# A change to a kernel

A Trainium2 kernel in raw Bass. Each change is traced through the code before it is run; then its result is given, and at the end why.

## The inputs

From the reference program:

~~~python
kernel_name = 'mk_flamingo_gated_d2_seqx_r8_2b9ef7'
~~~

The reference program's inputs, by name, type and shape:

~~~text
x: float32 [2, 512, 128]
ctx_1024: float32 [2, 77, 128]
mask_BxS2_bk0: bool [2, 77]
g_xattn: float32 [2]
g_ffn: float32 [2]
L0_xattn_Wq: float32 [128, 128]
L0_xattn_Wk: float32 [64, 128]
L0_xattn_Wv: float32 [128, 128]
L0_xattn_Wo: float32 [128, 128]
L0_xattn_lambda_q1: float32 [64]
L0_xattn_lambda_k1: float32 [64]
L0_xattn_lambda_q2: float32 [64]
L0_xattn_lambda_k2: float32 [64]
L0_ffn_Wr: float32 [128, 8]
L0_ffn_br: float32 [8]
L0_ffn_W1: float32 [8, 128, 512]
L0_ffn_b1: float32 [8, 512]
L0_ffn_W2: float32 [8, 512, 128]
L0_ffn_b2: float32 [8, 128]
L1_xattn_Wq: float32 [128, 1024]
L1_xattn_Wkv: float32 [128, 2048]
L1_xattn_Wo: float32 [1024, 128]
L1_xattn_bo: float32 [128]
L1_ffn_clip_x: float32 [1]
L1_ffn_clip_down: float32 [1]
L1_ffn_w_gate: float32 [352, 128]
L1_ffn_w_up: float32 [352, 128]
L1_ffn_w_down: float32 [128, 352]
~~~

## The kernel

This version passes the check below. Parts that the changes do not touch are left out, as marked.

~~~python
import math
from contextlib import ExitStack
import concourse.bass as bass
from concourse import mybir
F32 = mybir.dt.float32
F32R = mybir.dt.float32r
BF16 = mybir.dt.bfloat16
U8 = mybir.dt.uint8
ALU = mybir.AluOpType
ACT = mybir.ActivationFunctionType
AX = mybir.AxisListType.X
P = 128
B, N, D = 2, 512, 128
S = 77
T = B * N
NTILE = T // P
HD = D // 2
E, F = 8, 512
FT = F // P
H1, DH = 16, 64
INNER = H1 * DH
NI = INNER // P
HS = H1 * S
NB = -(-HS // P)
I = 352
IT = 3
ILAST = I - 2 * P
LAMBDA_INIT = 0.8 - 0.6 * math.exp(-0.3 * 12)
EPS = 1e-5
TOP_P = 0.8
QMAX = 127.0
MAGIC = 1.5 * 2.0 ** 23
NEG = -3.4028234663852886e38
CH_T0 = [0, 2, 5]
CH_NT = [2, 3, 3]
CAUSAL = S - N + 1
assert (N // P - 1) * P - 1 + CAUSAL <= 0, "rows before the last tile see no context token"
HG = [(0, 6), (6, 6), (12, 4)]
G3 = [(0, 3), (3, 3), (6, 2)]
EARLY = dict(ctxT=B * S, wkT2=2 * HD, wvT=D, woT=D, wq=D)
LATE = dict(b1T=E * FT, b2T=E, wr=E, gsc=6, br=E, bo=D, lam=4 * HD)
def ranges(widths):
    at, found = 0, {}
    for name, w in widths.items():
        found[name] = (at, at + w)
        at += w
    return found, at
def build(nc, x, early, late, mask, l1w_in, ffnw_in, experts, out):
    st = ExitStack()
    with st:
        def sb(name, shape, dt=F32):
            return st.enter_context(nc.sbuf_tensor(name, shape, dt))
        def sem(name):
            return st.enter_context(nc.semaphore(name))
        ps = st.enter_context(nc.psum_tensor("ps", [P, 8, 512], F32))
        gates_dram = nc.dram_tensor("gates_dram", (E, T), F32).ap()
        ident = sb("ident", [P, P])
# ... lines 58 to 63 left out
        def of(t, at, name):
            return t[:, at[name][0]:at[name][1]]
# ... lines 66 to 68 left out
        gth = sb("gth", [P, 6])
# ... lines 70 to 85 left out
        VV = sb("VV", [S, B, 2, D])
# ... lines 87 to 104 left out
        G = sb("G", [P, 2, T])
# ... lines 106 to 123 left out
        VOT = sb("VOT", [P, B, H1 * S])
        VO = sb("VO", [P, B, NB, D])
        usum = sb("usum", [P, B])
        urow = sb("urow", [P, B, D])
        tbo = sb("tbo", [P, D])
        SC = sb("SC", [P, B, H1, S])
        PR = sb("PR", [P, B, H1 * S])
        PT = sb("PT", [P, NB, P])
# ... lines 132 to 135 left out
        PTB = [PT, SC[:].rearrange("p b h s -> p (b h s)")[:, 0:NB * P].rearrange("p (j d) -> p j d", d=P)]
# ... lines 137 to 155 left out
        hq = l1w[:, 0:IT * T].rearrange("p (i t) -> p i t", i=IT)
        hmx = sb("hmx", [P, IT * 2])
        hmxr = sb("hmxr", [P, 1])
        hmxa = sb("hmxa", [P, 1])
        sh = sb("sh", [P, 1])
        shi = sb("shi", [P, 1])
        hqb = kv1T[:].rearrange("p a i b -> p (a i b)")[:, 0:IT * T // 2].bitcast(BF16).rearrange(
            "p (i t) -> p i t", i=IT)
        otmp = xT[:].rearrange("p (t d) -> p t d", d=D)
        names = """acc_zero x_loaded0 x_loaded1 x_loaded2 early_loaded late_loaded mask_loaded l1wa_loaded l1wb_loaded
            ffnw_loaded pool_const mask_ready dve_step pool_step
            lam_summed tanh_ready lam_exp tgli_ready kv0_ready kv0_evac a0_ready a0_evac_a a0_evac_d vv_evac
            ve_ready rstd_ready xn_ready xt_ready xt_evac sc0_ready nmx0_ready exp0_ready w_ready wt_ready wt_evac
            pv_ready sq_ready rms_ready x1_ready x2t_ready xhi_ready xlo_ready xt2_evac
            logit_ready lgsub_ready lgexp_ready gate_ready gt_ready gt_evac gt_stored
            prep_ready pevac_a pevac_d usum_ready u_ready urow_ready row_added
            vw_ready vw_evac acct_ready x2_ready vo_ready vo_evac
            wmx_ready wqf_ready wq_ready wq_evac sd_ready sd_evac
            sc1_ready sc1_masked nmx1_ready exp1_ready pr_ready pt_ready pt_evac_a pt_evac_d pv1_ready x3_ready
            xmx_ready xmxa_ready sxi_ready qf_a qf_d qt_ready q_ready gu_ready sl_ready h_ready hmx_ready hmxa_ready
            shi_ready hqf_ready hqf_ready_p hqb_ready dn_ready o_ready out_ready_p out_ready_d out_stored
            raw_loaded0 raw_loaded1 g_loaded0 g_loaded1 whi_ready w1_split w2_split up_done h32_ready hi_ready
            b1_ready lo_dve lo_pool down_done y_mul y_done""".split()
        s = {n: sem(n) for n in names}
        LAG = 2
        POOL_LO = [(0, 1), (1, 1), (3, 1)]
        def on_pool(e, ft, ci):
            return (ft, ci) in POOL_LO and not (fixed(e) and (e, ft) == (E - 1, FT - 1))
        def lo_count(e, ft, ci):
            pool = on_pool(e, ft, ci)
            before = [(f, c) for f in range(FT) for c in range(2) if (f, c) < (ft, ci) and on_pool(e, f, c) == pool]
            each = len(POOL_LO) if pool else 2 * FT - len(POOL_LO)
            return s["lo_pool" if pool else "lo_dve"], each * e + len(before) + 1
        def h_slot(ft, ci):
            return (ft % 2) * 2 + ci
        def y_bank(slot, ci):
            return 4 + slot * 2 + ci
        def earlier(e, ft, back):
            m = ft - back
            return e + m // FT, m % FT, not (isinstance(e, int) and FT * e + m < 0)
        def fixed(e):
            return isinstance(e, int)
        def tok(c):
            return CH_T0[c] * P, CH_NT[c] * P
        PVB = [(3, 0), (4, 1), (5, 2)]
        X2B = [3, 4, 5]
        SCB = [[2, 3, 4], [5, 6, 7]]
        VOU = [(b, j0, nj) for b in range(B) for j0, nj in ((0, 4), (4, 4), (8, 2))]
        VOB = [0, 1]
        GUB = 2
        HQ_DVE, HQ_POOL = 0, 4
        PREP = ([("kT", a, n, 0) for a, n in G3] + [("A", a, n, par) for par in range(2) for a, n in G3]
                + [("vT", a, n, 0) for a, n in G3])
        VWORK = [("VOT", a, n, par) for par in range(2) for a, n in G3]
        def prep_copies(unit, bank, copy):
            kind, n0, cnt, par = unit
            if kind in ("kT", "vT"):
                dst = (kT1 if kind == "kT" else vT1)[:, n0:n0 + cnt, :]
                return copy(dst.rearrange("p i d -> p (i d)"), ps[:, bank, 0:cnt * B * S], 1.0)
            src = ps[:, bank, 0:cnt * B * S].rearrange("p (i b s) -> p i b s", b=B, s=S)
            dst = A1[:] if kind == "A" else VOT[:].rearrange("p b (h s) -> p b h s", s=S)
            dst = dst.rearrange("p b (i two) s -> p i two b s", two=2)[:, n0:n0 + cnt, par, :, :]
            return copy(dst, src, DH ** -0.5 if kind == "A" else 1.0)
        def vo_copies(v, copy):
            b, j0, nj = VOU[v]
            full = min(nj, HS // P - j0)
            last = copy(VO[:, b, j0:j0 + full, :].rearrange("p j d -> p (j d)"), ps[:, VOB[v % 2], 0:full * P], 1.0)
            if full < nj:
                w = HS % P
                last = copy(VO[0:w, b, j0 + full, :], ps[0:w, VOB[v % 2], full * P:(full + 1) * P], 1.0)
            return last
        def pt_copies_a(b, copy):
            dst, w = PTB[b], HS % P
            copy(dst[:, 0:4, :].rearrange("p j d -> p (j d)"), ps[:, 2, :], 1.0)
            copy(dst[:, 8, :], ps[:, 4, 0:P], 1.0)
            return copy(dst[0:w, 9, :], ps[0:w, 4, P:2 * P], 1.0)
        def pt_copies_d(b, copy):
            return copy(PTB[b][:, 4:8, :].rearrange("p j d -> p (j d)"), ps[:, 3, :], 1.0)
        block = st.enter_context(nc.Block())
        @block.sync
        def _(eng):
            xv = x.rearrange("b (t p) d -> p b t d", p=P)
            eng.dma_start(xs[:, 0:2, :], xv[:, :, 3, :]).then_inc(s["x_loaded0"], 16)
            eng.dma_start(early_sb[:], early).then_inc(s["early_loaded"], 16)
            eng.dma_start(xs[:, 2:5, :], xv[:, 0, 0:3, :]).then_inc(s["x_loaded1"], 16)
            eng.dma_start(xs[:, 5:8, :], xv[:, 1, 0:3, :]).then_inc(s["x_loaded2"], 16)
            eng.dma_start(late_sb[:], late).then_inc(s["late_loaded"], 16)
            eng.dma_start(l1w[:, 0:2 * INNER], l1w_in[:, 0:2 * INNER]).then_inc(s["l1wa_loaded"], 16)
            def load_expert(e, slot):
                if not fixed(e) or e >= 2:
                    eng.wait_ge(s["w2_split"], e - 1)
                eng.dma_start(raw[:, slot, :], experts[bass.ds(e, 1), :, :].rearrange("a p f -> p (a f)")).then_inc(
                    s[f"raw_loaded{slot}"], 16)
            def load_gates(e, slot):
                if not fixed(e) or e >= 2:
                    eng.wait_ge(s["y_mul"], 2 * (e - 1))
                eng.dma_start(G[:, slot, :], gates_dram[bass.ds(e, 1), :].broadcast_to([P, T])).then_inc(
                    s[f"g_loaded{slot}"], 16)
            load_expert(0, 0)
            eng.dma_start(l1w[:, 2 * INNER:], l1w_in[:, 2 * INNER:]).then_inc(s["l1wb_loaded"], 16)
            load_expert(1, 1)
            eng.dma_start(mask_u8[:].rearrange("p b s -> p (b s)"), mask).then_inc(s["mask_loaded"], 16)
            eng.dma_start(wf_raw[:], ffnw_in).then_inc(s["ffnw_loaded"], 16)
            load_expert(2, 0)
            load_expert(3, 1)
            eng.wait_ge(s["gt_evac"], 2)
            eng.dma_start(gates_dram, gateT[:]).then_inc(s["gt_stored"], 16)
            eng.wait_ge(s["gt_stored"], 16)
            load_gates(0, 0)
            load_gates(1, 1)
            with eng.Fori(2, E - 3, 2) as e:
                for slot in range(2):
                    load_gates(e + slot, slot)
                    load_expert(e + slot + 2, slot)
            load_gates(E - 2, 0)
            load_gates(E - 1, 1)
            ov = out.rearrange("b (t p) d -> p b t d", p=P)
            eng.wait_ge(s["out_ready_p"], 1)
            eng.dma_start(ov[:, :, 3, :], xs[:, 0:2, :]).then_inc(s["out_stored"], 16)
            eng.dma_start(ov[:, 0, 0:2, :], xs[:, 2:4, :]).then_inc(s["out_stored"], 16)
            eng.wait_ge(s["out_ready_d"], 1)
            eng.dma_start(ov[:, 0, 2, :], xs[:, 4, :]).then_inc(s["out_stored"], 16)
            eng.dma_start(ov[:, 1, 0:3, :], xs[:, 5:8, :]).then_inc(s["out_stored"], 16)
            eng.wait_ge(s["out_stored"], 64)
        @block.gpsimd
        def _(eng):
            steps = [0]
            def step(ins):
                steps[0] += 1
                ins.then_inc(s["pool_step"], 1)
                eng.wait_ge(s["pool_step"], steps[0])
            def inv_root(c, n):
                t0, nt = CH_T0[c], CH_NT[c]
                eng.wait_ge(s["ve_ready"], n)
                eng.tensor_tensor(rstd[:, t0:t0 + nt], ve[:, t0:t0 + nt], mhalf[:, t0:t0 + nt], ALU.pow).then_inc(
                    s["rstd_ready"], 1)
# ... lines 292 to 301 left out
            def split_low(e, slot):
                eng.wait_ge(s["whi_ready"], 2 * e + 1)
                if not fixed(e) or e >= 2:
                    eng.wait_ge(s["up_done"], 2 * FT * (e - 1))
                eng.tensor_tensor(w1lo[:, slot, :], raw[:, slot, 0:F], w1hi[:, slot, :].bitcast(F32),
                                  ALU.subtract).then_inc(s["w1_split"], 1)
                eng.wait_ge(s["whi_ready"], 2 * e + 2)
                if not fixed(e) or e >= 2:
                    eng.wait_ge(s["down_done"], 2 * FT * (e - 1))
                eng.tensor_tensor(w2lo[:, slot, :], raw[:, slot, F:], w2hi[:, slot, :].bitcast(F32),
                                  ALU.subtract).then_inc(s["w2_split"], 1)
            def inv_rms(c):
                t0, nt = CH_T0[c], CH_NT[c]
                eng.wait_ge(s["sq_ready"], c + 1)
                step(eng.tensor_scalar(ms[:, t0:t0 + nt], ss[:, t0:t0 + nt], 1.0 / D, EPS, ALU.mult, ALU.add))
                eng.tensor_tensor(rms[:, t0:t0 + nt], ms[:, t0:t0 + nt], mhalf[:, t0:t0 + nt], ALU.pow).then_inc(
                    s["rms_ready"], 1)
# ... lines 319 to 331 left out
            def expert(e, slot):
                for ft in range(FT):
                    if ft == 2 and (1 <= e < E - 1 if fixed(e) else True):
                        split_low(e + 1, 1 - slot)
                    for ci in range(2):
                        if on_pool(e, ft, ci):
                            hs = h_slot(ft, ci)
                            eng.wait_ge(s["hi_ready"], 2 * (FT * e + ft) + ci + 1)
                            eng.tensor_tensor(hlo[:, hs, :], h32[:, hs, :], hhi[:, hs, :].bitcast(F32),
                                              ALU.subtract).then_inc(s["lo_pool"], 1)
            expert(0, 0)
            expert(1, 1)
            with eng.Fori(2, E - 3, 2) as e:
                for slot in range(2):
                    expert(e + slot, slot)
            expert(E - 2, 0)
            expert(E - 1, 1)
            eng.wait_ge(s["wmx_ready"], 1)
            for c in range(7):
                w = D if c < 6 else I
                last = eng.tensor_scalar(wqf[:, c * D:c * D + w], wf_raw[:, c * D:c * D + w], winv[:, c:c + 1], MAGIC,
                                         ALU.mult, ALU.add)
            last.then_inc(s["wqf_ready"], 1)
            inv_root(0, 7)
            eng.wait_ge(s["x2_ready"], 3)
            for b in range(B):
                t0, nt = CH_T0[1 + b], CH_NT[1 + b]
                eng.wait_ge(s["urow_ready"], b + 1)
                eng.tensor_tensor(xs[:, t0:t0 + nt, :], xs[:, t0:t0 + nt, :],
                                  urow[:, b, :].unsqueeze(1).broadcast_to([P, nt, D]), ALU.add).then_inc(s["row_added"], 1)
            inv_root(1, 8)
            inv_root(2, 9)
            inv_root(0, 10)
            RMAX = bass.bass_isa.ReduceOp.absmax
            eng.wait_ge(s["xmx_ready"], 1)
            eng.partition_all_reduce(xmxa[:], xmx[:], P, RMAX).then_inc(s["xmxa_ready"], 1)
            eng.wait_ge(s["hmx_ready"], 1)
            eng.partition_all_reduce(hmxa[:], hmxr[:], P, RMAX).then_inc(s["hmxa_ready"], 1)
            eng.wait_ge(s["shi_ready"], 1)
            half, it = divmod(HQ_POOL, IT)
            t = slice(half * 512, (half + 1) * 512)
            eng.tensor_scalar(hq[:, it, t], hq[:, it, t], shi[:], MAGIC, ALU.mult, ALU.add).then_inc(s["hqf_ready_p"], 1)
            eng.wait_ge(s["o_ready"], 1)
            eng.tensor_tensor(xs[:, 0:4, :], xs[:, 0:4, :], otmp[:, 0:4, :], ALU.add).then_inc(s["out_ready_p"], 1)
        @block.scalar
        def _(eng):
            eng.wait_ge(s["kv0_ready"], 1)
            eng.activation(kv0T[:].rearrange("p a b -> p (a b)"), ps[:, 7, 0:2 * B * S], ACT.Copy).then_inc(s["kv0_evac"], 1)
            eng.wait_ge(s["late_loaded"], 16)
            eng.activation(gth[:, 0:4], gsc[:, 0:4], ACT.Tanh)
            eng.activation(gth[:, 4:6], gsc[:, 4:6], ACT.Tanh, scale=0.5).then_inc(s["tanh_ready"], 1)
            eng.wait_ge(s["a0_ready"], 1)
            eng.activation(A0[:, :, 0, :], ps[:, 6, 0:B * S].rearrange("p (b s) -> p b s", b=B), ACT.Copy,
                           scale=HD ** -0.5).then_inc(s["a0_evac_a"], 1)
            def xt_evac(c):
                t0, w = tok(c)
                eng.wait_ge(s["xt_ready"], c + 1)
                eng.activation(xT[:, t0:t0 + w], ps[:, c, 0:w], ACT.Copy).then_inc(s["xt_evac"], 1)
            def exps(c):
                eng.wait_ge(s["nmx0_ready"], c + 1)
                for j in range(CH_NT[c]):
                    for h in range(2):
                        i = 2 * (CH_T0[c] + j) + h
                        last = eng.activation(E0[:, CH_T0[c] + j, h, :], ps[:, 3 + c, (2 * j + h) * S:(2 * j + h + 1) * S],
                                              ACT.Exp, bias=nmx0[:, i:i + 1], accum_out=se0[:, i:i + 1])
                last.then_inc(s["exp0_ready"], 1)
            def wt_evac(c):
                t0, nt = CH_T0[c], CH_NT[c]
                eng.wait_ge(s["wt_ready"], c + 1)
                eng.activation(wT[:, t0:t0 + nt, :].rearrange("p t d -> p (t d)"), ps[0:S, c, 0:nt * P],
                               ACT.Copy).then_inc(s["wt_evac"], 1)
            def squares(c):
                eng.wait_ge(s["pv_ready"], c + 1)
                for j in range(CH_NT[c]):
                    t = CH_T0[c] + j
                    last = eng.activation(sq[:, t, :], ps[:, PVB[c][0], j * D:(j + 1) * D], ACT.Square,
                                          accum_out=ss[:, t:t + 1])
                last.then_inc(s["sq_ready"], 1)
            def split_high(e, slot):
                eng.wait_ge(s[f"raw_loaded{slot}"], 8 * (e - slot) + 16)
                if not fixed(e) or e >= 2:
                    eng.wait_ge(s["up_done"], 2 * FT * (e - 1))
                eng.activation(w1hi[:, slot, :], raw[:, slot, 0:F], ACT.Copy).then_inc(s["whi_ready"], 1)
                if not fixed(e) or e >= 2:
                    eng.wait_ge(s["down_done"], 2 * FT * (e - 1))
                eng.activation(w2hi[:, slot, :], raw[:, slot, F:], ACT.Copy).then_inc(s["whi_ready"], 1)
            def copy(dst, src, scale):
                return eng.activation(dst, src, ACT.Copy, scale=scale)
            def prep_evacs(lo, hi):
                for u in range(lo, hi):
                    if u % 2 == 0:
                        eng.wait_ge(s["prep_ready"], u + 1)
                        prep_copies(PREP[u], 6, copy).then_inc(s["pevac_a"], 1)
            for c in range(3):
                xt_evac(c)
            vvp = ps[0:S, 5, :].rearrange("p (b a d) -> p b a d", b=B, a=2)
            eng.activation(VV[:, :, 0, :], vvp[:, :, 0, :], ACT.Copy)
            eng.wait_ge(s["tgli_ready"], 1)
            eng.activation(VV[:, :, 1, :], vvp[:, :, 1, :], ACT.Copy, scale=tgli[0:S, :]).then_inc(s["vv_evac"], 1)
            eng.wait_ge(s["lam_summed"], 1)
            eng.activation(lam_e[:], lam_s[:], ACT.Exp).then_inc(s["lam_exp"], 1)
# ... lines 433 to 447 left out
            for c in range(3):
                t0, w = tok(c)
                eng.wait_ge(s["x2t_ready"], c + 1)
                eng.activation(xhi[:, t0:t0 + w], ps[:, X2B[c], 0:w], ACT.Copy).then_inc(s["xhi_ready"], 1)
            for c in range(3):
                t0, w = tok(c)
                eng.wait_ge(s["xlo_ready"], c + 1)
                eng.activation(xT[:, t0:t0 + w], ps[:, X2B[c], 0:w], ACT.Copy).then_inc(s["xt2_evac"], 1)
            def expert(e, slot):
                eng.wait_ge(s["b1_ready"], e + 1)
                for ft in range(FT):
# ... lines 459 to 471 left out
                    if fixed(e) and (e, ft) == (1, 1):
                        for i in range(2):
                            eng.wait_ge(s["gt_ready"], i + 1)
                            eng.activation(gateT[:, i * 512:(i + 1) * 512], ps[0:E, 6 + i, :], ACT.Copy).then_inc(
                                s["gt_evac"], 1)
                    if ft == 2 and (1 <= e < E - 1 if fixed(e) else True):
# ... lines 478 to 485 left out
            for u, unit in enumerate(VWORK):
                eng.wait_ge(s["vw_ready"], u + 1)
                prep_copies(unit, u % 2, copy).then_inc(s["vw_evac"], 1)
            eng.wait_ge(s["xt_ready"], 4)
            eng.activation(xT[:, 0:2 * P], ps[:, 5, 0:2 * P], ACT.Copy).then_inc(s["xt_evac"], 1)
            eng.wait_ge(s["vw_evac"], len(VWORK))
            for b in range(B):
                eng.activation(PR[:, b, :], VOT[:, b, :], ACT.Copy, scale=1.0 / S, accum_out=usum[:, b:b + 1]).then_inc(
                    s["usum_ready"], 1)
            eng.wait_ge(s["usum_ready"], B)
            for h in range(H1):
                if h in [h0 for h0, nh in HG]:
                    eng.wait_ge(s["nmx1_ready"], [h0 for h0, nh in HG].index(h) + 1)
                last = eng.activation(PR[:, 0, h * S:(h + 1) * S], SC[:, 0, h, :], ACT.Exp, bias=nmx1[:, 0, h:h + 1],
                                      accum_out=se1[:, 0, h:h + 1])
            last.then_inc(s["exp1_ready"], 1)
            def vo_evacs(lo, hi):
                for v in range(lo, hi):
                    eng.wait_ge(s["vo_ready"], v + 1)
                    vo_copies(v, copy).then_inc(s["vo_evac"], 1)
            vo_evacs(0, 2)
            eng.wait_ge(s["nmx1_ready"], len(HG) + 1)
            eng.activation(PR[:, 1, :], SC[:, 1, :, :].rearrange("p h s -> p (h s)"), ACT.Exp).then_inc(s["exp1_ready"], 1)
            vo_evacs(2, 4)
            eng.wait_ge(s["pt_ready"], 1)
            pt_copies_a(0, copy).then_inc(s["pt_evac_a"], 1)
            vo_evacs(4, 6)
            eng.wait_ge(s["pt_ready"], 2)
            pt_copies_a(1, copy).then_inc(s["pt_evac_a"], 1)
            eng.wait_ge(s["wq_ready"], 1)
            for n in range(2):
                eng.activation(wguT[:, n, :, :].rearrange("p t d -> p (t d)"), ps[:, 6 + n, 0:IT * P], ACT.Copy, bias=-MAGIC)
            eng.activation(wdT[:, 0:2, :].rearrange("p t d -> p (t d)"), ps[:, 5, 0:2 * P], ACT.Copy, bias=-MAGIC)
            eng.activation(wdT[0:ILAST, 2, :], ps[0:ILAST, 5, 2 * P:3 * P], ACT.Copy, bias=-MAGIC).then_inc(s["wq_evac"], 1)
            eng.wait_ge(s["sd_ready"], 1)
            eng.activation(sdg[:], ps[:, 5, 3 * P:4 * P], ACT.Copy, scale=gth[:, 3:4]).then_inc(s["sd_evac"], 1)
            eng.wait_ge(s["sxi_ready"], 1)
            eng.activation(xn[:, 4:8, :], xn[:, 4:8, :], ACT.Copy, scale=sxi[:], bias=MAGIC).then_inc(s["qf_a"], 1)
            for u in range(2 * IT):
                half, it = divmod(u, IT)
# ... lines 526 to 529 left out
                eng.activation(sl[0:rows, u % 2, :], ps[0:rows, 2 * (u % 3) + GUB, :], ACT.Silu,
                               scale=gsx[0:rows, it:it + 1]).then_inc(s["sl_ready"], 1)
            eng.wait_ge(s["shi_ready"], 1)
            for u in range(2 * IT):
                if u not in (HQ_DVE, HQ_POOL):
                    half, it = divmod(u, IT)
                    rows = P if it < 2 else ILAST
                    hv = hq[0:rows, it, half * 512:(half + 1) * 512]
                    eng.activation(hv, hv, ACT.Copy, scale=shi[0:rows, :], bias=MAGIC).then_inc(s["hqf_ready"], 1)
        @block.tensor
        def _(eng):
            def tr(dst, src, n=P):
                return eng.transpose(dst, src, ident[0:n, 0:n])
            def mm(dst, lhsT, rhs, start=True, stop=True):
                return eng.matmul(dst, lhsT, rhs, start=start, stop=stop)
            eng.wait_ge(s["early_loaded"], 16)
            mm(ps[:, 7, 0:B * S], wkT2, ctxT)
            mm(ps[:, 7, B * S:2 * B * S], wvT, ctxT).then_inc(s["kv0_ready"], 1)
            for b in range(B):
                mm(ps[0:S, 5, b * 256:b * 256 + P], ctxT[:, b * S:(b + 1) * S], wvT)
# ... lines 550 to 556 left out
            def transposes(c, bank, n):
                eng.wait_ge(s["xn_ready"], n)
                for j in range(CH_NT[c]):
                    last = tr(ps[:, bank, j * P:(j + 1) * P], xn[:, CH_T0[c] + j, :])
                return last
            def batch(c, j):
                return j if c == 0 else c - 1
            def scores(c):
                eng.wait_ge(s["xt_evac"], c + 1)
                for j in range(CH_NT[c]):
                    t = CH_T0[c] + j
                    last = mm(ps[:, 3 + c, j * 2 * S:(j + 1) * 2 * S], xT[:, t * P:(t + 1) * P],
                              A0[:, batch(c, j), :, :].rearrange("p h s -> p (h s)"))
                last.then_inc(s["sc0_ready"], 1)
            def attend(c):
                eng.wait_ge(s["w_ready"], c + 1)
                for j in range(CH_NT[c]):
                    last = tr(ps[0:S, c, j * P:(j + 1) * P], Wt[:, CH_T0[c] + j, :])
                last.then_inc(s["wt_ready"], 1)
                eng.wait_ge(s["wt_evac"], c + 1)
                for a in range(2):
                    for j in range(CH_NT[c]):
                        last = mm(ps[:, PVB[c][a], j * P:(j + 1) * P], wT[:, CH_T0[c] + j, :], VV[:, batch(c, j), a, :])
                last.then_inc(s["pv_ready"], 1)
# ... lines 581 to 594 left out
            def prep(lo, hi):
                for u in range(lo, hi):
                    if u == 0:
                        eng.wait_ge(s["l1wa_loaded"], 16)
                    if u == 3 * len(G3):
                        eng.wait_ge(s["l1wb_loaded"], 16)
                    if u == len(G3):
                        eng.wait_ge(s["pevac_a"], (u + 1) // 2)
                        eng.wait_ge(s["pevac_d"], u // 2)
                    elif u >= 2:
                        eng.wait_ge(s["pevac_a" if u % 2 == 0 else "pevac_d"], (u - 2) // 2 + 1)
                    products(PREP[u], 6 + u % 2).then_inc(s["prep_ready"], 1)
            def vwork(lo, hi):
                for u in range(lo, hi):
                    if u == 0:
                        eng.wait_ge(s["h32_ready"], 2 * (FT * (E - 1) + 3))
                    if u >= 2:
                        eng.wait_ge(s["vw_evac"], u - 1)
                    products(VWORK[u], u % 2).then_inc(s["vw_ready"], 1)
# ... lines 614 to 633 left out
            def up(e, ft, slot):
# ... lines 635 to 645 left out
                for ci in range(2):
# ... lines 647 to 649 left out
                    mm(dst, wh, xlo[:, t], False, False)
                    mm(dst, wl, xhi[:, t], False, True).then_inc(s["up_done"], 1)
            def down(e, ft, slot):
                if ft == 0:
# ... lines 654 to 659 left out
                for ci in range(2):
# ... lines 661 to 664 left out
                    mm(dst, wh, hlo[:, hs, :], False, False)
                    mm(dst, wl, hhi[:, hs, :], False, ft == FT - 1).then_inc(s["down_done"], 1)
            def expert(e, slot):
                for ft in range(FT):
# ... lines 669 to 672 left out
                    if fixed(e) and (e, ft) == (0, 1):
                        eng.wait_ge(s["pevac_d"], len(PREP) // 2)
                        for t in range(NTILE):
                            last = mm(ps[:, 7, t * E:(t + 1) * E], xT[:, t * P:(t + 1) * P], wr_sb)
# ... lines 677 to 699 left out
            def vo(lo, hi):
                for v in range(lo, hi):
                    b, j0, nj = VOU[v]
                    if v < 2:
                        eng.wait_ge(s["vw_evac"], len(VWORK))
                    else:
                        eng.wait_ge(s["vo_evac"], v - 1)
                    for m in range(nj):
                        w = min(P, HS - (j0 + m) * P)
                        last = tr(ps[0:w, VOB[v % 2], m * P:(m + 1) * P], VOT[:, b, (j0 + m) * P:(j0 + m) * P + w])
                    last.then_inc(s["vo_ready"], 1)
            def transposed_probs(b):
                eng.wait_ge(s["pr_ready"], b + 1)
                if b == 1:
                    eng.wait_ge(s["pt_evac_a"], 1)
                    eng.wait_ge(s["pt_evac_d"], 1)
                for j in range(NB):
                    w = min(P, HS - j * P)
                    last = tr(ps[0:w, 2 + j // 4, (j % 4) * P:(j % 4 + 1) * P], PR[:, b, j * P:j * P + w])
                last.then_inc(s["pt_ready"], 1)
            transposes(0, 5, 7).then_inc(s["xt_ready"], 1)
            eng.wait_ge(s["xt_evac"], 4)
            eng.wait_ge(s["x2_ready"], 3)
            for b in range(B):
                for gi, (h0, nh) in enumerate(HG):
                    mm(ps[:, SCB[b][gi], 0:nh * S], xT[:, b * P:(b + 1) * P],
                       A1[:, b, h0:h0 + nh, :].rearrange("p h s -> p (h s)")).then_inc(s["sc1_ready"], 1)
            vo(0, 2)
            eng.wait_ge(s["wqf_ready"], 1)
            eng.wait_ge(s["sc1_masked"], 6)
            for n in range(2):
                for t in range(IT):
                    c = n * IT + t
                    tr(ps[:, 6 + n, t * P:(t + 1) * P], wqf[:, c * D:(c + 1) * D])
            for t in range(IT):
                w = P if t < 2 else ILAST
                last = tr(ps[0:w, 5, t * P:(t + 1) * P], wqf[:, 6 * D + t * P:6 * D + t * P + w])
            last.then_inc(s["wq_ready"], 1)
            mm(ps[:, 5, 3 * P:4 * P], wsc[:, 6:7].broadcast_to([P, P]), ident[:]).then_inc(s["sd_ready"], 1)
            vo(2, 4)
            transposed_probs(0)
            vo(4, 6)
            eng.wait_ge(s["usum_ready"], B)
            eng.wait_ge(s["vo_evac"], len(VOU))
            for b in range(B):
                last = mm(ps[:, 1, b * P:(b + 1) * P], usum[:, b:b + 1].broadcast_to([P, P]), ident[:])
            last.then_inc(s["u_ready"], 1)
            transposed_probs(1)
            eng.wait_ge(s["urow_ready"], B)
            for b in range(B):
                eng.wait_ge(s["pt_evac_a"], b + 1)
                eng.wait_ge(s["pt_evac_d"], b + 1)
                for j in range(NB):
                    w = min(P, HS - j * P)
                    last = mm(ps[:, b, 0:P], PTB[b][0:w, j, :], VO[0:w, b, j, :], j == 0, j == NB - 1)
                last.then_inc(s["pv1_ready"], 1)
            eng.wait_ge(s["wq_evac"], 1)
            eng.wait_ge(s["sd_evac"], 1)
            eng.wait_ge(s["x3_ready"], B)
            for half in range(2):
                eng.wait_ge(s["qf_d" if half == 0 else "qf_a"], 1)
                for j in range(4):
                    last = tr(ps[:, half, j * P:(j + 1) * P], xn[:, 4 * half + j, :])
                last.then_inc(s["qt_ready"], 1)
            for u in range(2 * IT):
                half, it = divmod(u, IT)
                rows = P if it < 2 else ILAST
# ... lines 767 to 772 left out
            for half in range(2):
                eng.wait_ge(s["hqb_ready"], IT * (half + 1))
                for t in range(4 * half, 4 * half + 4):
                    for it in range(IT):
# ... lines 777 to 781 left out
        def _(eng):
            steps = [0]
            def step(ins):
                steps[0] += 1
                ins.then_inc(s["dve_step"], 1)
                return steps[0]
            def after(n):
                eng.wait_ge(s["dve_step"], n)
            def norm_stats(c):
                t0, nt = CH_T0[c], CH_NT[c]
                for j in range(t0, t0 + nt):
                    last = eng.bn_stats(stats[:, j, :], xs[:, j, :])
                after(step(last))
                for j in range(t0, t0 + nt):
                    last = eng.bn_aggr(mv[:, j, :], stats[:, j, :])
                after(step(last))
                eng.tensor_scalar(ve[:, t0:t0 + nt], mv[:, t0:t0 + nt, 1], EPS, None, ALU.add).then_inc(s["ve_ready"], 1)
            def normalise(c, n):
                eng.wait_ge(s["rstd_ready"], n)
                for j in range(CH_T0[c], CH_T0[c] + CH_NT[c]):
                    last = eng.tensor_scalar(xn[:, j, :], xs[:, j, :], mv[:, j, 0:1], rstd[:, j:j + 1],
                                             ALU.subtract, ALU.mult)
                return last
            def copy(dst, src, scale):
                if scale != 1.0:
                    return eng.tensor_scalar(dst, src, scale, None, ALU.mult)
                return eng.tensor_copy(dst, src)
            def prep_evacs(lo, hi):
                for u in range(lo, hi):
                    if u % 2 == 1:
                        eng.wait_ge(s["prep_ready"], u + 1)
                        prep_copies(PREP[u], 7, copy).then_inc(s["pevac_d"], 1)
            for c in range(3):
                eng.wait_ge(s[f"x_loaded{c}"], 16)
# ... lines 816 to 819 left out
            after(step(eng.tensor_tensor(lam_pr[:], lam_in[:, 0:2, :], lam_in[:, 2:4, :], ALU.mult)))
            eng.tensor_reduce(lam_s[:], lam_pr[:], AX, ALU.add).then_inc(s["lam_summed"], 1)
            eng.wait_ge(s["tanh_ready"], 1)
            eng.tensor_scalar(sig127[:], gth[:, 4:6], 0.5 / QMAX, 0.5 / QMAX, ALU.mult, ALU.add)
            tbo_step = step(eng.tensor_scalar(tbo[:], bo_bc, gth[:, 1:2], None, ALU.mult))
            eng.tensor_scalar(tgli[:], gth[:, 0:1], 1.0 - LAMBDA_INIT, None, ALU.mult).then_inc(s["tgli_ready"], 1)
            eng.wait_ge(s["a0_ready"], 1)
            eng.tensor_scalar(A0[:, :, 1, :], ps[:, 7, 0:B * S].rearrange("p (b s) -> p b s", b=B), HD ** -0.5, None,
                              ALU.mult).then_inc(s["a0_evac_d"], 1)
            normalise(2, 3).then_inc(s["xn_ready"], 1)
            def row_max(c):
                nt = CH_NT[c]
                eng.wait_ge(s["sc0_ready"], c + 1)
                eng.tensor_reduce(nmx0[:, 2 * CH_T0[c]:2 * (CH_T0[c] + nt)],
                                  ps[:, 3 + c, 0:nt * 2 * S].rearrange("p (h s) -> p h s", s=S), AX, ALU.max,
                                  negate=True).then_inc(s["nmx0_ready"], 1)
            def weights(c):
                t0, nt = CH_T0[c], CH_NT[c]
                eng.wait_ge(s["exp0_ready"], c + 1)
                after(step(eng.reciprocal(rc0[:, 2 * t0:2 * (t0 + nt)], se0[:, 2 * t0:2 * (t0 + nt)])))
                ev = E0[:, t0:t0 + nt, :, :].rearrange("p t h s -> p (t h) s")
                after(step(eng.tensor_tensor(ev, ev, rc0[:, 2 * t0:2 * (t0 + nt)].unsqueeze(2).broadcast_to([P, 2 * nt, S]),
                                             ALU.mult)))
                eng.scalar_tensor_tensor(Wt[:, t0:t0 + nt, :], E0[:, t0:t0 + nt, 1, :], nlam[:],
                                         E0[:, t0:t0 + nt, 0, :], ALU.mult, ALU.add).then_inc(s["w_ready"], 1)
            def residual1(c):
                eng.wait_ge(s["rms_ready"], c + 1)
                for j in range(CH_NT[c]):
                    t = CH_T0[c] + j
                    last = eng.scalar_tensor_tensor(xs[:, t, :], ps[:, PVB[c][1], j * P:(j + 1) * P], rms[:, t:t + 1],
                                                    xs[:, t, :], ALU.mult, ALU.add)
                last.then_inc(s["x1_ready"], 1)
                eng.wait_ge(s["x1_ready"], c + 1)
                norm_stats(c)
# ... lines 854 to 871 left out
            def low_input(c):
                t0, w = tok(c)
                eng.wait_ge(s["xhi_ready"], c + 1)
                eng.tensor_tensor(xlo[:, t0:t0 + w], ps[:, X2B[c], 0:w], xhi[:, t0:t0 + w].bitcast(F32),
                                  ALU.subtract).then_inc(s["xlo_ready"], 1)
            normalise(2, 6).then_inc(s["xn_ready"], 1)
            for c in range(3):
# ... lines 879 to 881 left out
            pe_ = pr[:].unsqueeze(3).broadcast_to([P, NTILE, E, E])
            def router(part):
                if part == 1:
                    eng.wait_ge(s["logit_ready"], 1)
# ... lines 886 to 888 left out
                    eng.tensor_tensor(lg[:], lg[:], lmx[:].unsqueeze(2).broadcast_to([P, NTILE, E]),
                                      ALU.subtract).then_inc(s["lgsub_ready"], 1)
                if part == 2:
                    eng.wait_ge(s["lgexp_ready"], 1)
# ... lines 893 to 905 left out
            def bias_of(e, slot):
                eng.tensor_scalar(b1cur[:, slot, :], b1T[:, bass.ds(FT * e, FT)], 1.0, None, ALU.mult).then_inc(
                    s["b1_ready"], 1)
            def expert(e, slot):
                for ft in range(FT):
                    for ci in range(2):
# ... lines 912 to 918 left out
                        if not on_pool(e, ft, ci):
                            eng.wait_ge(s["hi_ready"], n)
                            eng.tensor_tensor(hlo[:, hs, :], h32[:, hs, :], hhi[:, hs, :].bitcast(F32),
                                              ALU.subtract).then_inc(s["lo_dve"], 1)
                    if ft == 2 and (1 <= e < E - 1 if fixed(e) else True):
                        bias_of(e + 1, 1 - slot)
# ... lines 925 to 941 left out
            def take_y(e, slot, ci):
                eng.wait_ge(s[f"g_loaded{slot}"], 8 * (e - slot) + 16)
                t = slice(ci * 512, (ci + 1) * 512)
                eng.wait_ge(s["down_done"], 2 * (FT * e + FT - 1) + ci + 1)
                if not fixed(e) or e >= 1:
                    eng.wait_ge(s["y_done"], 2 * (e - 1) + ci + 1)
                eng.scalar_tensor_tensor(ytmp[:, ci, :], ps[:, y_bank(slot, ci), :], b2T[:, bass.ds(e, 1)],
                                         G[:, slot, t], ALU.add, ALU.mult).then_inc(s["y_mul"], 1)
                eng.wait_ge(s["y_mul"], 2 * e + ci + 1)
                eng.tensor_tensor(acc[:, t], acc[:, t], ytmp[:, ci, :], ALU.add).then_inc(s["y_done"], 1)
            eng.wait_ge(s["acc_zero"], 1)
            bias_of(0, 0)
# ... lines 954 to 963 left out
            for n, (t0, t1) in enumerate(((0, 2), (2, 4), (4, 8))):
                eng.wait_ge(s["acct_ready"], 1 if t1 <= 4 else 2)
                eng.scalar_tensor_tensor(xs[:, t0:t1, :], ps[:, 2 + t0 // 4, (t0 % 4) * P:(t0 % 4 + t1 - t0) * P].rearrange(
                    "p (t d) -> p t d", d=D), gth[:, 2:3], xs[:, t0:t1, :], ALU.mult, ALU.add).then_inc(s["x2_ready"], 1)
                if n == 0:
                    eng.wait_ge(s["x2_ready"], 1)
# ... lines 970 to 974 left out
            def masked(b, gi):
                h0, nh = HG[gi]
                eng.wait_ge(s["sc1_ready"], 3 * b + gi + 1)
                eng.tensor_tensor(SC[:, b, h0:h0 + nh, :], ps[:, SCB[b][gi], 0:nh * S].rearrange("p (h s) -> p h s", s=S),
                                  maskadd[:, b, :].unsqueeze(1).broadcast_to([P, nh, S]), ALU.add).then_inc(
                    s["sc1_masked"], 1)
            def normalised_probs(b):
                eng.wait_ge(s["exp1_ready"], b + 1)
                after(step(eng.reciprocal(rc1[:, b, :], se1[:, b, :])))
                prv = PR[:, b, :].rearrange("p (h s) -> p h s", s=S)
                eng.tensor_tensor(prv, prv, rc1[:, b, :].unsqueeze(2).broadcast_to([P, H1, S]), ALU.mult).then_inc(
                    s["pr_ready"], 1)
            for gi, (h0, nh) in enumerate(HG):
                masked(0, gi)
                eng.wait_ge(s["sc1_masked"], gi + 1)
                eng.tensor_reduce(nmx1[:, 0, h0:h0 + nh], SC[:, 0, h0:h0 + nh, :], AX, ALU.max, negate=True).then_inc(
                    s["nmx1_ready"], 1)
            for gi in range(len(HG)):
                masked(1, gi)
            eng.wait_ge(s["sc1_masked"], 2 * len(HG))
            after(step(eng.tensor_reduce(nmx1[:, 1, :], SC[:, 1, :, :], AX, ALU.max)))
            eng.tensor_tensor(SC[:, 1, :, :], SC[:, 1, :, :], nmx1[:, 1, :].unsqueeze(2).broadcast_to([P, H1, S]),
                              ALU.subtract).then_inc(s["nmx1_ready"], 1)
            normalised_probs(0)
            eng.wait_ge(s["exp1_ready"], 2)
            after(step(eng.tensor_reduce(se1[:, 1, :], PR[:, 1, :].rearrange("p (h s) -> p h s", s=S), AX, ALU.add)))
            normalised_probs(1)
            eng.wait_ge(s["u_ready"], 1)
            for b in range(B):
                eng.scalar_tensor_tensor(urow[:, b, :], ps[:, 1, b * P:(b + 1) * P], gth[:, 1:2], tbo[:],
                                         ALU.mult, ALU.add).then_inc(s["urow_ready"], 1)
            eng.wait_ge(s["pt_ready"], 1)
            pt_copies_d(0, copy).then_inc(s["pt_evac_d"], 1)
            for c in (1, 2):
                eng.wait_ge(s["row_added"], c)
                norm_stats(c)
            eng.wait_ge(s["pt_ready"], 2)
            pt_copies_d(1, copy).then_inc(s["pt_evac_d"], 1)
            normalise(1, 8)
            after(step(normalise(2, 9)))
            n_xmx = step(eng.tensor_reduce(xmx[:, 0:1], xn[:, 2:8, :], mybir.AxisListType.XY, ALU.max,
                                           apply_absolute_value=True))
            after(x2b)
            for b in range(B):
                eng.wait_ge(s["pv1_ready"], b + 1)
                eng.scalar_tensor_tensor(xs[:, b, :], ps[:, b, 0:P], gth[:, 1:2], xs[:, b, :], ALU.mult, ALU.add).then_inc(
                    s["x3_ready"], 1)
            eng.wait_ge(s["x3_ready"], B)
            norm_stats(0)
            after(step(normalise(0, 10)))
            after(n_xmx)
            eng.tensor_reduce(xmx[:, 1:2], xn[:, 0:2, :], mybir.AxisListType.XY, ALU.max, apply_absolute_value=True).then_inc(
                s["xmx_ready"], 1)
            eng.wait_ge(s["xmxa_ready"], 1)
            after(step(eng.scalar_tensor_tensor(sx[:], xmxa[:, 0:1], xmxa[:, 1:2], sig127[:, 0:1], ALU.max, ALU.mult)))
            eng.reciprocal(sxi[:], sx[:]).then_inc(s["sxi_ready"], 1)
            eng.wait_ge(s["sxi_ready"], 1)
            eng.tensor_scalar(xn[:, 0:4, :], xn[:, 0:4, :], sxi[:], MAGIC, ALU.mult, ALU.add).then_inc(s["qf_d"], 1)
            eng.tensor_scalar(gsx[:], wsc[:, 0:6], sx[:], None, ALU.mult)
            eng.memset(hmx[:], 0.0)
            for half in range(2):
                eng.wait_ge(s["qt_ready"], half + 1)
                q = qT[:, half * 512:(half + 1) * 512]
                after(step(eng.tensor_scalar(q, ps[:, half, :], MAGIC, QMAX, ALU.subtract, ALU.min)))
                eng.tensor_scalar(q, q, -QMAX - 1.0, None, ALU.max).then_inc(s["q_ready"], 1)
            def largest(u):
                half, it = divmod(u, IT)
                rows = P if it < 2 else ILAST
                eng.wait_ge(s["h_ready"], u + 1)
                return step(eng.tensor_reduce(hmx[0:rows, u:u + 1], hq[0:rows, it, half * 512:(half + 1) * 512], AX, ALU.max,
                                              apply_absolute_value=True))
            for u in range(2 * IT):
                half, it = divmod(u, IT)
                rows = P if it < 2 else ILAST
                hv = hq[0:rows, it, half * 512:(half + 1) * 512]
                eng.wait_ge(s["sl_ready"], u + 1)
                eng.scalar_tensor_tensor(hv, ps[0:rows, 2 * (u % 3) + GUB + 1, :], gsx[0:rows, 3 + it:4 + it],
                                         sl[0:rows, u % 2, :], ALU.mult, ALU.mult).then_inc(s["h_ready"], 1)
                if u >= 1:
                    n = largest(u - 1)
            n = largest(2 * IT - 1)
            after(n)
            eng.tensor_reduce(hmxr[:], hmx[:], AX, ALU.max).then_inc(s["hmx_ready"], 1)
            eng.wait_ge(s["hmxa_ready"], 1)
            after(step(eng.tensor_tensor(sh[:], hmxa[:], sig127[:, 1:2], ALU.mult)))
            eng.reciprocal(shi[:], sh[:]).then_inc(s["shi_ready"], 1)
            eng.wait_ge(s["sd_evac"], 1)
            sd_step = step(eng.tensor_scalar(sdgs[:], sdg[:], sh[:], None, ALU.mult))
            eng.wait_ge(s["shi_ready"], 1)
            scaled = 0
            for u in range(2 * IT):
                half, it = divmod(u, IT)
                rows = P if it < 2 else ILAST
                t = slice(half * 512, (half + 1) * 512)
                if u == HQ_DVE:
                    after(step(eng.tensor_scalar(hq[:, it, t], hq[:, it, t], shi[:], MAGIC, ALU.mult, ALU.add)))
                elif u == HQ_POOL:
                    eng.wait_ge(s["hqf_ready_p"], 1)
                else:
                    scaled += 1
                    eng.wait_ge(s["hqf_ready"], scaled)
                after(step(eng.tensor_scalar(hqb[0:rows, it, t], hq[0:rows, it, t], MAGIC, QMAX, ALU.subtract, ALU.min)))
                eng.tensor_scalar(hqb[0:rows, it, t], hqb[0:rows, it, t], -QMAX - 1.0, None, ALU.max).then_inc(
                    s["hqb_ready"], 1)
            after(sd_step)
            for half in range(2):
                eng.wait_ge(s["dn_ready"], half + 1)
                o = otmp[:, 4 * half:4 * half + 4, :]
                eng.tensor_tensor(o, ps[:, half, :].rearrange("p (t d) -> p t d", d=D),
                                  sdgs[:].unsqueeze(1).broadcast_to([P, 4, D]), ALU.mult).then_inc(s["o_ready"], 1)
            eng.wait_ge(s["o_ready"], 2)
            eng.tensor_tensor(xs[:, 4:8, :], xs[:, 4:8, :], otmp[:, 4:8, :], ALU.add).then_inc(s["out_ready_d"], 1)
def kernel(**inputs):
    import numpy as _np
    import concourse.bacc as _bacc
    from concourse import mybir as _mybir
    from concourse.bass_utils import run_bass_kernel_spmd as _run
    a = {k: _np.asarray(v) for k, v in inputs.items()}
    def rows(v):
        v = v.reshape(1, -1)
        return _np.broadcast_to(v, (P, v.shape[1]))
    def tiles(w):
        return w.reshape(-1, P, w.shape[1]).transpose(1, 0, 2).reshape(P, -1)
    def padded(w):
        return tiles(_np.concatenate([w, _np.ones((IT * P - I, D), w.dtype)]))
# ... lines 1100 to 1118 left out
    for name, v in sent.items():
        v = _np.ascontiguousarray(v)
        arrays[f"in_{name}"] = v
        args.append(nc.dram_tensor(f"in_{name}", v.shape, _mybir.dt.from_np(v.dtype), kind="ExternalInput").ap())
    args.append(nc.dram_tensor("out_0", (B, N, D), F32, kind="ExternalOutput").ap())
# ... lines 1124 to 1127 left out
~~~

## The check

Each version is built for the chip and then run in the instruction-level simulator with its race detector on. The run must end, and the outputs must be finite and agree with the reference within bounds. A version can fail by a data race, a semaphore race, a deadlock, NaN or inf, wrong values, a read of memory that it has not written, or a refusal by the build. The simulator fills memory that was never written with NaN and refuses most reads of bytes that still belong to an earlier tile.

## Change 1, to the kernel above

~~~diff
--- before.py
+++ after.py
@@ -168,7 +168,7 @@
             ve_ready rstd_ready xn_ready xt_ready xt_evac sc0_ready nmx0_ready exp0_ready w_ready wt_ready wt_evac
             pv_ready sq_ready rms_ready x1_ready x2t_ready xhi_ready xlo_ready xt2_evac
             logit_ready lgsub_ready lgexp_ready gate_ready gt_ready gt_evac gt_stored
-            prep_ready pevac_a pevac_d usum_ready u_ready urow_ready row_added
+            prep_ready pevac_a pevac_d usum_ready u_ready urow_evac row_added
             vw_ready vw_evac acct_ready x2_ready vo_ready vo_evac
             wmx_ready wqf_ready wq_ready wq_evac sd_ready sd_evac
             sc1_ready sc1_masked nmx1_ready exp1_ready pr_ready pt_ready pt_evac_a pt_evac_d pv1_ready x3_ready
@@ -227,10 +227,12 @@
         def pt_copies_a(b, copy):
             dst, w = PTB[b], HS % P
             copy(dst[:, 0:4, :].rearrange("p j d -> p (j d)"), ps[:, 2, :], 1.0)
+            if b == 0:
+                copy(dst[:, 4:8, :].rearrange("p j d -> p (j d)"), ps[:, 3, :], 1.0)
             copy(dst[:, 8, :], ps[:, 4, 0:P], 1.0)
             return copy(dst[0:w, 9, :], ps[0:w, 4, P:2 * P], 1.0)
-        def pt_copies_d(b, copy):
-            return copy(PTB[b][:, 4:8, :].rearrange("p j d -> p (j d)"), ps[:, 3, :], 1.0)
+        def pt_copy_d(copy):
+            return copy(PTB[1][:, 4:8, :].rearrange("p j d -> p (j d)"), ps[:, 3, :], 1.0)
         block = st.enter_context(nc.Block())
         @block.sync
         def _(eng):
@@ -353,10 +355,11 @@
                                          ALU.mult, ALU.add)
             last.then_inc(s["wqf_ready"], 1)
             inv_root(0, 7)
+            eng.wait_ge(s["urow_evac"], 1)
+            step(eng.tensor_tensor(urow[:], urow[:], tbo[:].unsqueeze(1).broadcast_to([P, B, D]), ALU.add))
             eng.wait_ge(s["x2_ready"], 3)
             for b in range(B):
                 t0, nt = CH_T0[1 + b], CH_NT[1 + b]
-                eng.wait_ge(s["urow_ready"], b + 1)
                 eng.tensor_tensor(xs[:, t0:t0 + nt, :], xs[:, t0:t0 + nt, :],
                                   urow[:, b, :].unsqueeze(1).broadcast_to([P, nt, D]), ALU.add).then_inc(s["row_added"], 1)
             inv_root(1, 8)
@@ -503,6 +506,9 @@
                 for v in range(lo, hi):
                     eng.wait_ge(s["vo_ready"], v + 1)
                     vo_copies(v, copy).then_inc(s["vo_evac"], 1)
+            eng.wait_ge(s["u_ready"], 1)
+            eng.activation(urow[:].rearrange("p b d -> p (b d)"), ps[:, 2, 0:B * P], ACT.Copy, scale=gth[:, 1:2]).then_inc(
+                s["urow_evac"], 1)
             vo_evacs(0, 2)
             eng.wait_ge(s["nmx1_ready"], len(HG) + 1)
             eng.activation(PR[:, 1, :], SC[:, 1, :, :].rearrange("p h s -> p (h s)"), ACT.Exp).then_inc(s["exp1_ready"], 1)
@@ -712,7 +718,6 @@
                 eng.wait_ge(s["pr_ready"], b + 1)
                 if b == 1:
                     eng.wait_ge(s["pt_evac_a"], 1)
-                    eng.wait_ge(s["pt_evac_d"], 1)
                 for j in range(NB):
                     w = min(P, HS - j * P)
                     last = tr(ps[0:w, 2 + j // 4, (j % 4) * P:(j % 4 + 1) * P], PR[:, b, j * P:j * P + w])
@@ -724,6 +729,11 @@
                 for gi, (h0, nh) in enumerate(HG):
                     mm(ps[:, SCB[b][gi], 0:nh * S], xT[:, b * P:(b + 1) * P],
                        A1[:, b, h0:h0 + nh, :].rearrange("p h s -> p (h s)")).then_inc(s["sc1_ready"], 1)
+            eng.wait_ge(s["usum_ready"], B)
+            eng.wait_ge(s["sc1_masked"], 3)
+            for b in range(B):
+                last = mm(ps[:, 2, b * P:(b + 1) * P], usum[:, b:b + 1].broadcast_to([P, P]), ident[:])
+            last.then_inc(s["u_ready"], 1)
             vo(0, 2)
             eng.wait_ge(s["wqf_ready"], 1)
             eng.wait_ge(s["sc1_masked"], 6)
@@ -737,18 +747,14 @@
             last.then_inc(s["wq_ready"], 1)
             mm(ps[:, 5, 3 * P:4 * P], wsc[:, 6:7].broadcast_to([P, P]), ident[:]).then_inc(s["sd_ready"], 1)
             vo(2, 4)
+            eng.wait_ge(s["urow_evac"], 1)
             transposed_probs(0)
             vo(4, 6)
-            eng.wait_ge(s["usum_ready"], B)
-            eng.wait_ge(s["vo_evac"], len(VOU))
-            for b in range(B):
-                last = mm(ps[:, 1, b * P:(b + 1) * P], usum[:, b:b + 1].broadcast_to([P, P]), ident[:])
-            last.then_inc(s["u_ready"], 1)
             transposed_probs(1)
-            eng.wait_ge(s["urow_ready"], B)
             for b in range(B):
                 eng.wait_ge(s["pt_evac_a"], b + 1)
-                eng.wait_ge(s["pt_evac_d"], b + 1)
+                if b == 1:
+                    eng.wait_ge(s["pt_evac_d"], 1)
                 for j in range(NB):
                     w = min(P, HS - j * P)
                     last = mm(ps[:, b, 0:P], PTB[b][0:w, j, :], VO[0:w, b, j, :], j == 0, j == NB - 1)
@@ -999,17 +1005,11 @@
             eng.wait_ge(s["exp1_ready"], 2)
             after(step(eng.tensor_reduce(se1[:, 1, :], PR[:, 1, :].rearrange("p (h s) -> p h s", s=S), AX, ALU.add)))
             normalised_probs(1)
-            eng.wait_ge(s["u_ready"], 1)
-            for b in range(B):
-                eng.scalar_tensor_tensor(urow[:, b, :], ps[:, 1, b * P:(b + 1) * P], gth[:, 1:2], tbo[:],
-                                         ALU.mult, ALU.add).then_inc(s["urow_ready"], 1)
-            eng.wait_ge(s["pt_ready"], 1)
-            pt_copies_d(0, copy).then_inc(s["pt_evac_d"], 1)
             for c in (1, 2):
                 eng.wait_ge(s["row_added"], c)
                 norm_stats(c)
             eng.wait_ge(s["pt_ready"], 2)
-            pt_copies_d(1, copy).then_inc(s["pt_evac_d"], 1)
+            pt_copy_d(copy).then_inc(s["pt_evac_d"], 1)
             normalise(1, 8)
             after(step(normalise(2, 9)))
             n_xmx = step(eng.tensor_reduce(xmx[:, 0:1], xn[:, 2:8, :], mybir.AxisListType.XY, ALU.max,
@@ -1061,21 +1061,27 @@
             eng.wait_ge(s["sd_evac"], 1)
             sd_step = step(eng.tensor_scalar(sdgs[:], sdg[:], sh[:], None, ALU.mult))
             eng.wait_ge(s["shi_ready"], 1)
+            def h_part(u):
+                half, it = divmod(u, IT)
+                return slice(0, P if it < 2 else ILAST), it, slice(half * 512, (half + 1) * 512)
+            def clipped_below(u, n):
+                after(n)
+                h = hqb[h_part(u)]
+                eng.tensor_scalar(h, h, -QMAX - 1.0, None, ALU.max).then_inc(s["hqb_ready"], 1)
             scaled = 0
             for u in range(2 * IT):
-                half, it = divmod(u, IT)
-                rows = P if it < 2 else ILAST
-                t = slice(half * 512, (half + 1) * 512)
+                part = h_part(u)
                 if u == HQ_DVE:
-                    after(step(eng.tensor_scalar(hq[:, it, t], hq[:, it, t], shi[:], MAGIC, ALU.mult, ALU.add)))
+                    after(step(eng.tensor_scalar(hq[part], hq[part], shi[:], MAGIC, ALU.mult, ALU.add)))
                 elif u == HQ_POOL:
                     eng.wait_ge(s["hqf_ready_p"], 1)
                 else:
                     scaled += 1
                     eng.wait_ge(s["hqf_ready"], scaled)
-                after(step(eng.tensor_scalar(hqb[0:rows, it, t], hq[0:rows, it, t], MAGIC, QMAX, ALU.subtract, ALU.min)))
-                eng.tensor_scalar(hqb[0:rows, it, t], hqb[0:rows, it, t], -QMAX - 1.0, None, ALU.max).then_inc(
-                    s["hqb_ready"], 1)
+                n = step(eng.tensor_scalar(hqb[part], hq[part], MAGIC, QMAX, ALU.subtract, ALU.min))
+                if u >= 1:
+                    clipped_below(u - 1, n - 1)
+            clipped_below(2 * IT - 1, n)
             after(sd_step)
             for half in range(2):
                 eng.wait_ge(s["dn_ready"], half + 1)
~~~

### Trace

1. The diff, hunk by hunk.
   - Semaphore list: `urow_ready` becomes `urow_evac`.
   - `pt_copies_a`: for b = 0 it also copies bank 3 into `PTB[0][:, 4:8, :]`. `pt_copy_d` serves only `PTB[1]`.
   - Pool: waits `urow_evac` 1, adds `tbo` to `urow` as a step, and drops the per-b `urow_ready` wait.
   - Scalar: waits `u_ready`, then copies bank 2 columns 0:256 into `urow`, scaled by `gth[:, 1:2]`, before `vo_evacs(0, 2)`.
   - Tensor: `transposed_probs(1)` loses its `pt_evac_d` wait.
   - Tensor: the usum matmuls move from bank 1 to bank 2 and run before `vo(0, 2)`, behind `usum_ready` 2 and `sc1_masked` 3.
   - Tensor: a `urow_evac` wait is added before `transposed_probs(0)`. The waits `usum_ready`, `vo_evac` 6 and `urow_ready` 2 go away late in the stream. `pt_evac_d` is waited on only for b = 1.
   - Vector: the `urow` ops and the b = 0 bank 3 copy go away.
   - Vector: the hqb clipping is software-pipelined through `h_part` and `clipped_below`.

2. Names. Every printed use of `urow_ready` (Pool, tensor, vector) is removed. `urow_evac` has one increment, on the scalar copy, and two waits for 1. `pt_evac_d` now has one increment in all, and its only remaining wait is for 1. No printed wait is left with an unreachable count.

3. Is bank 2 free for the moved matmuls? `SCB[0]` is `[2, 3, 4]`, so `masked(0, 0)` reads bank 2. The vector engine issues `masked(0, 0..2)` first, so `sc1_masked` 3 stands for exactly those three. `usum_ready` 2 comes from the scalar engine before its exps. The two matmuls fill columns 0:128 and 128:256, each a single start-and-stop group, so the second clearing the written bits harms nothing. The next writer of bank 2 is `transposed_probs(0)`, behind `eng.wait_ge(s["urow_evac"], 1)`. This closes.

4. Can the early `u_ready` wait on scalar close a cycle? Scalar reaches it after the 16 exps, which need `nmx1_ready` 1..3. Those need `sc1_ready` 1..3, and tensor issues them before any new wait. Tensor's `sc1_masked` 3 needs only vector, and `usum_ready` 2 only scalar work already issued. Pool's `urow_evac` wait follows `inv_root(0, 7)`, which feeds `transposes(0, 5, 7)`; nothing before `urow_evac` needs a later Pool result. No cycle.

5. Operands of the new copies. Scalar reads PSUM as fp32 and takes a [P, 1] scale. `gth[:, 1:2]` was written by scalar before `tanh_ready`; vector waits on that and then raises `tgli_ready`, which scalar waits on, so the value has landed. Pool's add reads `urow` and `tbo`, both in SBUF. `tbo` is written by vector long before the `ve_ready` 7 that Pool has passed. `step` makes Pool wait for its own add, so the row additions that follow read finished `urow`. Legal and ordered.

6. Bank 3 for b = 0. `transposed_probs(0)` writes banks 2, 3 and 4. Scalar now copies all of them, and the last copy raises `pt_evac_a`. ScalarE is a strict FIFO, so that count covers the bank 3 copy. `transposed_probs(1)` waits `pt_evac_a` 1 before overwriting. `PTB[0]` is complete at the same count, which the b = 0 product waits for. This closes.

7. hqb pipeline, by hand. u = 0: the in-place `hq` scaling takes one step and is waited on; the first hqb pass gives n. u = 1: the next pass gives n + 1, and `clipped_below(0, ...)` waits for the previous count. u = 2 to 5 add one step each, since `clipped_below` increments `hqb_ready` and not `dve_step`. The last call uses n for part 5. `hqb_ready` rises in part order to 6, and tensor waits 3 and 6. The tuple `(slice, it, slice)` gives the old indices. This closes.

8. The removed tensor waits, above all `eng.wait_ge(s["vo_evac"], len(VOU))`. It stood before the bank 1 matmuls and so also covered everything later on tensor, including the products into `ps[:, b, 0:P]`, banks 0 and 1. `VOU` by hand: v = 0, 1, 2 are b = 0 with j0 = 0, 4, 8; v = 3, 4, 5 are b = 1. `VOB[v % 2]` puts v = 4 in bank 0 and v = 5 in bank 1. Does anything else order the copy of v = 4 before the b = 0 product?

9. Scalar's program order is `vo_evacs(0, 2)`, exp b = 1, `vo_evacs(2, 4)`, `pt_copies_a(0)` (`pt_evac_a` 1), `vo_evacs(4, 6)` (`vo_evac` 5 and 6), `pt_copies_a(1)` (`pt_evac_a` 2). Tensor after the change: `vo(4, 6)` waits `vo_evac` 3 for v = 4 and 4 for v = 5. `transposed_probs(1)` waits `pr_ready` 2 and `pt_evac_a` 1. The b = 0 product waits `pt_evac_a` 1 and nothing more. `pr_ready` 2 comes from vector through `exp1_ready` 2, which scalar raised before `vo_evacs(2, 4)`. None of these counts includes `vo_evac` 5.

10. The accesses: scalar's `vo_copies(4)` has full = min(4, 9 - 4) = 4 and reads `ps[:, 0, 0:512]`. Tensor's `mm(ps[:, b, 0:P], ...)` at b = 0 writes `ps[:, 0, 0:128]`. They share the bank, all quadrants and the first 128 columns. The Trainium skill's page on PSUM requires semaphore guarding by bank and quadrant, since the hardware neither arbitrates nor stalls. The ten transposes of `transposed_probs(1)` between v = 5 and the product give scalar time, but no synchronisation.

11. The rest of the same removal. For b = 0 the `VO` rows come from v = 0, 1, 2, all copied before `pt_evac_a` 1. For b = 1, `pt_evac_a` 2 follows `vo_evacs(4, 6)` on scalar, so `VO[:, 1]` and bank 1 are safe. Vector's bank 1 read no longer exists, so dropping `urow_ready` there costs nothing. Only bank 0 at b = 0 is exposed.

12. Weighing. Semaphore counts, the pipeline, operand legality and the move to bank 2 all close. One fault remains: tensor's first b = 0 product overwrites bank 0 with nothing ordering it after scalar's copy of v = 4. The missing order holds on every schedule, although the delays may let the values come out right. The forecast is a data race on PSUM bank 0, reported by the race detector.

Verdict before the run: it fails with a data race (chance of passing: 6 in 100).

### Result

The version failed with a data race.

~~~text
PsumBankConflict: PSUM bank conflict (core 0): PE WRITE(ps) and the earlier Activation READ(ps) both use PSUM bank 0, partitions 0-31, and nothing orders them: the earlier instruction is Activation instruction #169 and engine PE is only synchronized with Activation instructions through #168.
Prior Instruction I-773 : ACT Activation wait:S[vo_ready]>=5 out=[dt.float32@VO_set+1792:[[2560, 128], [1, 512]]] in=[dt.float32@ps_set:[[4096, 128], [1, 512]], 0, 1, 0] func=ActivationFunctionType.Copy  update:S[vo_evac]++1
Current Instruction I-1416 :  PE Matmult wait:S[pt_evac_a]>=1 out=[dt.float32@ps_set:[[4096, 128], [1, 128]]] in=[dt.float32@VO_set:[[2560, 128], [1, 128]], dt.float32@PT_set:[[1280, 128], [1, 128]]] start_tensor_calc=True stop_tensor_calc=False tile_size=(128, 128) tile_position=(0, 0) 
~~~

## Trying a fix

Steps 8 to 10 found it. I-773, waiting `vo_ready` 5, is `vo_copies(4)` reading 512 columns of bank 0; I-1416 is the b = 0 product behind `pt_evac_a` 1. Activation #169 is that copy; PE is synchronised through #168. Tensor needs `vo_evac` before the products.

~~~diff
--- before.py
+++ after.py
@@ -752,4 +752,5 @@
             vo(4, 6)
             transposed_probs(1)
+            eng.wait_ge(s["vo_evac"], len(VOU))
             for b in range(B):
                 eng.wait_ge(s["pt_evac_a"], b + 1)
~~~

`vo_evac` reaches 6 only after the copies of v = 4 and 5, so both banks are free before the products. Scalar needs `pt_ready` 1 and `vo_ready` 6 to get there, and tensor raises both before the new wait, so no cycle forms. The count equals the six copies. The remaining risk is a second fault hidden by the first, in the `urow` path or the clipping pipeline; the trace's recount of those holds. Chance of passing: 92 in 100.

The patched version passed the check.

The run confirms that the added `vo_evac` wait, with the rest of the change kept, passes; it was not run on a chip. The patch cures the fault. `len(VOU)` asks one count more than the b = 0 product needs: that product now also waits for the copy of v = 5. By the code, a count of 5 there would do, since `pt_evac_a` 2 covers b = 1; it was not run. "the six copies" are six calls: v = 2 and v = 5 copy twice.

## Why change 1 failed

The Trainium skill's PSUM page gives the rule: a semaphore must order two engines on one bank and quadrant. Before the change, the full-count `vo_evac` wait ahead of the usum matmuls also held back every later tensor write. On a chip nothing holds the product back either. An overlap would give `PSUM_COLLISION` and wrong read data, spoiling `VO[:, 1]`. Whether they overlap in time there is not run.

The trace in hindsight. The forecast was right, and steps 8 to 10 decided it. Step 11's finding that only bank 0 at b = 0 is exposed agrees with the code, since `pt_evac_a` 2 follows `vo_evacs(4, 6)` in scalar order. The patched version keeps the bank 2 move, the scalar and Pool `urow` path and the pipelined clipping. No run tested those parts one by one.

To carry over. When a wait is moved or removed, list every later access on that engine that the wait also covered, and check that a semaphore count still orders each one after the other engines' earlier conflicting accesses. In PSUM, any access by another engine to the same bank and quadrant conflicts.
